# A change to a kernel

A Trainium2 kernel in raw Bass. Each change is traced through the code before it is run; then its result is given, and at the end why.

## The inputs

From the reference program:

~~~python
kernel_name = 'mk_gnn_resnorm_d2_gnn_r32_9b8321'
~~~

The reference program's inputs, by name, type and shape:

~~~text
x: float32 [3125, 128]
src: int32 [103125]
dst: int32 [103125]
edge_type_8: int32 [103125]
edge_weight: float32 [103125]
L0_gnn_conv_w: float32 [3, 128, 128]
L0_gnn_conv_b: float32 [3, 128]
L0_gnn_lin_w: float32 [128, 512]
L0_gnn_lin_b: float32 [128]
L1_gnn_bases: float32 [4, 128, 128]
L1_gnn_w_comp: float32 [8, 4]
~~~

## The kernel

This version passes the check below. Parts that the changes do not touch are left out, as marked.

~~~python
import concourse.bass as bass
from concourse import mybir
from contextlib import ExitStack
def build_program(nc, x, src, dst, etype, eweight, conv_w, conv_b, lin_w, lin_b, bases, w_comp, out):
    fp32, bf16 = mybir.dt.float32, mybir.dt.bfloat16
    i32, u32 = mybir.dt.int32, mybir.dt.uint32
    ALU = mybir.AluOpType
    ACT = mybir.ActivationFunctionType
    AX = mybir.AxisListType
    ds = bass.ds
    P = 128
    N, D = x.shape
    E = src.shape[0]
    LAYERS = conv_w.shape[0]
    RELS, NB = w_comp.shape
    BLK = 125
    NBLK = N // BLK
    ROWL = E // BLK
    TILES = -(-E // P)
    TPB = 33
    BT = 3
# ... lines 22 to 30 stand in the diff
    PAIRS = DH * DN // 2
    DC = TS + TS % 2
    EC = DC + PAIRS
# ... lines 34 to 40 stand in the diff
    QW = BW * NBLK
    WIN = 256
# ... lines 43 to 46 left out
    NSMP = E // SSTEP // BLK
    GRP = 4
    GN = GRP * BW
    NGRP = -(-(N // BW) // GRP)
    CH = 480
# ... lines 52 to 54 left out
    CW = [CH] * (NCH - 1) + [N - CH * (NCH - 1)]
# ... lines 56 to 60 left out
    WN = 48
    WBACK = 21
    LO = [P * j // TPB - WBACK for j in range(TPB)]
# ... lines 64 to 69 left out
    with ctx:
# ... lines 71 to 74 left out
        ps = ctx.enter_context(nc.psum_tensor("ps", [P, 8, 512], fp32))
        arena = sb("arena", [P, ADJ], bf16)
        hT = sb("hT", [P, N], fp32)
        dinv_all = sb("dinv_all", [P, N], fp32)
# ... lines 79 to 83 left out
        ident = sb("ident", [P, P], fp32)
# ... lines 85 to 96 left out
        def carve(byte, cols, dt, size):
            return arena[:, byte // 2:(byte + cols * size) // 2].bitcast(dt)
# ... lines 99 to 131 left out
        wposf = sb("wposf", [P, PG], fp32)
        wpos = sb("wpos", [P, PG], u32)
# ... lines 134 to 137 left out
                for a in range(2)] for s in range(SLOTS // 2)]
# ... lines 139 to 162 stand in the diff
        aggf = carve(120640, NB * P, fp32, 4).rearrange("p (b n) -> p b n", b=NB)
        aggD = carve(122688, NB * DN, fp32, 4).rearrange("p (b n) -> p b n", b=NB)
# ... lines 165 to 170 left out
        idxg = carve(124448, TPB, u32, 4)
        iota_w = carve(124608, CODES, fp32, 4)
        iota_l = carve(145280, BLK, fp32, 4)
        ystage = carve(125312, 2 * D, fp32, 4).rearrange("p (s d) -> p s d", s=2)
        ystageD = carve(126336, 2 * D, fp32, 4).rearrange("p (s d) -> p s d", s=2)
        gat = carve(127360, TPB * D, fp32, 4).rearrange("p (j d) -> p j d", j=TPB)
# ... lines 177 to 183 stand in the diff
        H4 = 12544
        g_h = [carve(H4 * l, N, fp32, 4) for l in range(LAYERS)]
        g_hs = carve(H4 * 3, N, fp32, 4)
        g_iota = carve(H4 * 4, N, fp32, 4)
        g_hot = carve(H4 * 5, N, fp32, 4)
        G0 = H4 * 6
        g_dst, g_src, g_w, g_ty = [carve(G0 + 3328 * a, TILES, dt, 4) for a, dt in enumerate((fp32, u32, fp32, fp32))]
# ... lines 191 to 250 left out
        s_back = [sem(f"reloaded{r}") for r in range(6)]
# ... lines 252 to 258 left out
        s_x1r = sem("x1_rows_loaded")
# ... lines 260 to 267 left out
        s_wjob = sem("node_windows_transposed")
        s_wev = sem("node_windows_copied")
        s_rel = sem("coefficients_of_layer_done")
        s_abs = sem("distances_ready")
        s_ho = sem("source_onehots_ready")
        s_md = sem("dense_moving_ready")
        s_sb = sem("quad_built")
        s_se = sem("quad_copied")
        s_dp = sem("dense_product_done")
        s_da = sem("dense_sum_copied")
        s_df = sem("dense_transformed")
        s_dv = sem("dense_variance")
        s_dsq = sem("dense_std")
        s_dy = sem("dense_normalised")
        s_dout = sem("dense_stored")
# ... lines 283 to 291 left out
        s_fv = sem("chunk_variance")
        s_fs = sem("chunk_std")
        s_y = sem("chunk_normalised")
        s_out = sem("chunk_stored")
# ... lines 296 to 325 left out
        def cover(j):
            need = min(N, (j + 1) * UBT * BLK)
# ... lines 328 to 333 stand in the diff
        GC = UBT * BLK
        GW = [min(N, GC * (c + 1)) - GC * c for c in range(NUB)]
        PASSES = 1 + LAYERS + NB
        def general_sp(sp):
# ... lines 338 to 342 left out
            sp.dma_start(g_bases[:, :, :], bases.rearrange("b i o -> i b o")).then_inc(e_ld, 16)
            sp.dma_start(g_linb[:, :], lin_b.rearrange("(o d) -> o d", o=1).broadcast_to([P, D])).then_inc(e_ld, 16)
# ... lines 345 to 353 left out
        def general_pool(pool):
            pool.wait_ge(s_x1d, 16 * NUB)
            nc.gpsimd.iota(g_iota[:, :], pattern=[[1, N]], base=0, channel_multiplier=0, allow_small_or_imprecise_dtypes=True).then_inc(e_io, 1)
# ... lines 357 to 371 left out
        def general_act(act):
            act.wait_ge(e_mm, TILES + 1)
            for c in range(NUB):
                ins = nc.scalar.activation(dinv_all[:, GC * c:GC * c + GW[c]], ps[:, c, 0:GW[c]], ACT.Sqrt, bias=onesf[:, 0:1])
# ... lines 376 to 395 left out
            def onehots(p):
                with dve.Fori(0, TILES) as t:
                    dve.wait_ge(e_mm, t + ((TILES + 1) * p + 1))
                    if p > 0:
                        V.tensor_copy(g_idx1[:, 0:1], g_src[:, ds(t, 1)]).then_inc(e_idx, 1)
                    if p <= LAYERS:
                        V.tensor_scalar(g_hot[:, :], g_iota[:, :], g_dst[:, ds(t, 1)], None, ALU.is_equal).then_inc(e_hot, 1)
                    else:
                        co = g_coef[:, ds(t, 1), p - 1 - LAYERS]
                        V.tensor_scalar(g_hot[:, :], g_iota[:, :], g_dst[:, ds(t, 1)], co, ALU.is_equal, ALU.mult).then_inc(e_hot, 1)
                dve.wait_ge(e_mm, (TILES + 1) * (p + 1))
# ... lines 407 to 463 left out
        def general_pe(pe):
# ... lines 465 to 508 left out
            for b in range(NB):
# ... lines 510 to 514 left out
                for j in range(NUB):
                    pe.wait_ge(e_lc, NUB * (1 + b) + j)
                    for q, s in enumerate(blocks_of(j)):
                        last = T.matmul(ps[0:BLK, 7, D * q:D * (q + 1)], g_hs[:, BLK * s:BLK * (s + 1)], g_bases[:, b, :], start=True, stop=True)
                    last.then_inc(e_lin, 1)
        @block.sync
        def _(sp):
# ... lines 522 to 532 left out
            sp.dma_start(compB[:, :], w_comp.rearrange("(o r) b -> o (r b)", o=1).broadcast_to([P, RELS * NB])).then_inc(s_wl, 16)
# ... lines 534 to 542 left out
            with nc.allow_non_contiguous_dma(reason="a column per row block"):
                sp.dma_start(dinv_col[0:BLK, :], dinv_d[0:N].rearrange("(s p) -> p s", p=BLK)).then_inc(s_dinvl, 16)
            sp.dma_start(dinv_all[:, :], dinv_d[0:N].rearrange("(o n) -> o n", o=1).broadcast_to([P, N])).then_inc(s_dinva, 16)
# ... lines 546 to 553 left out
            sp.dma_start(h_old[0], hT[:, :]).then_inc(s_hs, 16)
            A0 = NCH * (LAYERS - 1)
# ... lines 556 to 572 stand in the diff
                sp.dma_start(x1_d[b0 * BLK:b1 * BLK, :].rearrange("(s p) d -> p s d", p=BLK), xb[0:BLK, b0:b1, :]).then_inc(s_x1d, 16)
            FULL = P * (NCHK - 1)
            out_v = out[0:FULL, :].rearrange("(s p) d -> s p d", p=P)
            sp.wait_ge(s_flag, 1)
            covered = sp.value_load(flag[0:1, 0:1], min_val=0, max_val=1)
            with sp.If(covered == 1):
                sp.wait_ge(s_x1d, 16 * NUB)
# ... lines 580 to 595 stand in the diff
                sp.wait_ge(s_dout, 16 * DH)
# ... lines 597 to 674 left out
        def _(act):
# ... lines 676 to 695 left out
            for a in range(2):
                for q in range(3):
# ... lines 698 to 700 left out
                    for bb in range(nb):
                        ins = nc.scalar.copy(o[:, bb, :, :], ps[:, n % 7, 256 * bb:256 * bb + 256].rearrange("p (h g) -> p h g", h=2))
# ... lines 703 to 711 left out
            def write_block(c, i, slot):
# ... lines 713 to 715 left out
                at = i * (2 * GN) + slot * GN
                nc.scalar.copy(region[:, :, at:at + GN], ps[:, 3 + k % SLOTS, 0:GN * NBLK].rearrange("p (n s) -> p s n", s=NBLK), saturate=False).then_inc(s_ach, 1)
                counts = ps[:, 3 + k % SLOTS, 0:GN * NBLK]
                nc.scalar.activation(above[k % SLOTS], counts, ACT.Relu, bias=minus7[:, 0:1], accum_out=over[:, k:k + 1]).then_inc(s_adj, 1)
            def parts(l, t):
                if t < NUB:
                    b0, nb = blocks_of(t)[0], len(blocks_of(t))
                    act.wait_ge(s_uf, NUB * l + t + 1)
                    nc.scalar.copy(u[0:BLK, b0:b0 + nb, 0, :], work[0:BLK, t % 3, 0:nb * D].rearrange("p (s d) -> p s d", d=D)).then_inc(s_hi, 1)
                if 0 < t <= NUB:
                    b0, nb = blocks_of(t - 1)[0], len(blocks_of(t - 1))
                    act.wait_ge(s_r1, NUB * l + t)
                    nc.scalar.copy(u[0:BLK, b0:b0 + nb, 1, :], work[0:BLK, (t - 1) % 3, 0:nb * D].rearrange("p (s d) -> p s d", d=D)).then_inc(s_mid, 1)
# ... lines 729 to 747 left out
            for l in range(1, LAYERS):
                for t in range(NUB + 1):
# ... lines 750 to 757 stand in the diff
                if j < NUB:
                    b0, nb = blocks_of(j)[0], len(blocks_of(j))
                    act.wait_ge(s_var, j + 1)
                    nc.scalar.activation(rstd[0:BLK, b0:b0 + nb], mv[0:BLK, b0:b0 + nb, 1], ACT.Sqrt, bias=epst[0:BLK, 0:1]).then_inc(s_std, 1)
                if j > 0:
                    b0, nb = blocks_of(j - 1)[0], len(blocks_of(j - 1))
                    act.wait_ge(s_shift, j)
                    for q in range(b0, b0 + nb):
                        ins = nc.scalar.activation(xb[0:BLK, q, :], xb[0:BLK, q, :], ACT.Identity, bias=shift[0:BLK, q:q + 1], scale=rstd[0:BLK, q:q + 1])
                        ins.then_inc(s_x1, 1) if q == b0 + nb - 1 else ins.then_inc(s_ach, 1)
            act.wait_ge(s_flag, 1)
            covered = act.value_load(flag[0:1, 0:1], min_val=0, max_val=1)
            with act.If(covered == 1):
                act.wait_ge(s_zero, 4)
# ... lines 772 to 790 stand in the diff
                        else:
                            ins.then_inc(s_ach, 1)
                def root(c):
                    act.wait_ge(s_fv, c + 1)
                    nc.scalar.activation(fst[:, 8:9], fst[:, 7:8], ACT.Sqrt, bias=epst[:, 0:1]).then_inc(s_fs, 1)
                def root_dense(h):
                    act.wait_ge(s_dv, h + 1)
                    nc.scalar.activation(fstD[0:DN, 8:9], fstD[0:DN, 7:8], ACT.Sqrt, bias=epst[0:DN, 0:1]).then_inc(s_dsq, 1)
# ... lines 799 to 828 stand in the diff
                root_dense(DH - 1)
                root(NCHK - 1)
# ... lines 831 to 833 left out
        def _(dve):
            chain = [0]
            def link(ins):
                chain[0] = chain[0] + 1
                ins.then_inc(s_vch, 1)
                dve.wait_ge(s_vch, chain[0])
            def rolled(lo, hi, links, body):
                start = chain[0]
                with dve.Fori(lo, hi) as i:
                    chain[0] = (i - lo) * links + start
                    body(i)
                chain[0] = start + links * (hi - lo)
# ... lines 846 to 907 left out
            def onehots(k, pair, first, groups=2):
                if not first:
                    dve.wait_ge(s_blk, k - (SLOTS - 2))
                for a in range(2):
                    w = (P, QW)[a]
                    codes = sT[a][:, ds(k * 8, 8 * groups)].rearrange("p (j t) -> p j t", t=2)
                    V.tensor_tensor(hot[pair][a][:, 0:GRP * groups, 0:w, :], iota_v[:, None, 0:w, :].broadcast_to([P, GRP * groups, w, 2]),
                                    codes[:, :, None, :].broadcast_to([P, GRP * groups, w, 2]), ALU.is_equal).then_inc(s_hot, 1)
            def scaled(l, t):
# ... lines 917 to 920 left out
                bank = BANK0[t] if l == 0 else 5 + t % 3
# ... lines 922 to 941 left out
            def post(l, c):
                w, at = CW[c], CH * c
# ... lines 944 to 947 left out
                V.tensor_tensor(z, ps[:, agg_bank(l, c), 0:w], dinv_all[:, at:at + w], ALU.mult).then_inc(s_rd, 1)
                dve.wait_ge(s_rd, 2 * NCH * l + 2 * c + 1)
                V.tensor_scalar(m, z, b, 0.0, ALU.add, ALU.min).then_inc(s_rd, 1)
                dve.wait_ge(s_rd, 2 * NCH * l + 2 * c + 2)
                link(V.tensor_scalar(z, z, b, 0.0, ALU.add, ALU.max))
                link(V.tensor_tensor(h, h, z, ALU.add))
                dve.wait_ge(s_exp, NCH * l + c + 1)
# ... lines 955 to 967 stand in the diff
                        ins = V.scalar_tensor_tensor(cb, relw, s, cb, ALU.mult, ALU.add)
                    if r == RELS - 1 and b == NB - 1:
                        ins.then_inc(s_rel, 1)
                        dve.wait_ge(s_rel, 2 if dense else 1)
                    else:
                        link(ins)
            def windows():
                dve.wait_ge(s_wev, 4)
                dve.wait_ge(s_nid, 1)
                link(V.tensor_tensor(dstD[:, :], dstD[:, :], nodeD[:, :], ALU.subtract))
                link(V.tensor_scalar(insD[:, :], dstD[:, :], 0.0, None, ALU.is_ge))
                link(V.scalar_tensor_tensor(insD[:, :], dstD[:, :], 2.0, insD[:, :], ALU.is_lt, ALU.mult, accum_out=totals[:, 3:4]))
                link(V.tensor_tensor(wE[:, DC:EC], wE[:, DC:EC], insD[:, :], ALU.mult))
                link(V.tensor_scalar(srcHi[:, :], nloD[:, :], 0.5, 1.0 / BLK, ALU.add, ALU.mult))
# ... lines 982 to 988 stand in the diff
                if i == 1:
# ... lines 990 to 1015 left out
            dve.wait_ge(s_back[1], 48)
# ... lines 1017 to 1024 left out
            for c in range(NCH):
                post(L, c)
                if c == 0:
                    windows()
                    V.tensor_scalar(totals[:, 2:3], excess[:, :], 0.0, float(E) / P, ALU.is_equal, ALU.mult).then_inc(s_tot, 1)
                if c == 3:
                    dve.wait_ge(s_totp, 1)
                    link(V.tensor_scalar(flagf[0:1, 0:3], ps[0:1, 7, 0:3], float(E), None, ALU.is_equal))
# ... lines 1033 to 1043 stand in the diff
                    b0, nb = blocks_of(t)[0], len(blocks_of(t))
                    dve.wait_ge(s_lin, t + 1)
                    y = xb[0:BLK, b0:b0 + nb, :]
                    link(V.tensor_tensor(y, ps[0:BLK, 5 + t % 3, 0:nb * D].rearrange("p (s d) -> p s d", d=D), y, ALU.add))
                    for q in range(nb):
                        link(V.bn_stats(bnst[0:BLK, q, 0:6], xb[0:BLK, b0 + q, :]))
                    for q in range(nb):
                        ins = V.bn_aggr(mv[0:BLK, b0 + q, :], bnst[0:BLK, q, 0:6])
                        ins.then_inc(s_var, 1) if q == nb - 1 else link(ins)
                    dve.wait_ge(s_var, t + 1)
                if t > 0:
                    b0, nb = blocks_of(t - 1)[0], len(blocks_of(t - 1))
                    dve.wait_ge(s_std, t)
                    link(V.reciprocal(rstd[0:BLK, b0:b0 + nb], rstd[0:BLK, b0:b0 + nb]))
# ... lines 1058 to 1064 stand in the diff
            with dve.If(covered == 1):
                def indices(c, g, count=TPB):
                    a, w = GB[g], min(count, GB[g + 1]) - GB[g]
                    if w > 0:
                        V.tensor_copy(idxg[:, a:a + w], srcI[:, ds(c * TPB + a, w)]).then_inc(s_idx, 1)
# ... lines 1070 to 1072 left out
                def moving(c, q, head, n=BT):
                    if q >= MS:
                        dve.wait_ge(s_mu, c * TB + (q - MS + 1))
                    elif not head and q < TB % MS:
                        dve.wait_ge(s_mu, c * TB - (TB % MS - 1 - q))
# ... lines 1078 to 1094 stand in the diff
                def fold(c, batches=TB):
                    dve.wait_ge(s_mu, c * TB + batches)
                    link(V.tensor_tensor(acc[:, :], ps[:, 0, 0:NB * P], carry[:, :], ALU.add))
                    V.tensor_copy(carry[:, :], ps[:, 1, 0:NB * P]).then_inc(s_fold, 1)
                    dve.wait_ge(s_fold, c + 1)
                def stats(c):
# ... lines 1101 to 1105 left out
                    V.bn_aggr(fst[:, 6:8], fst[:, 0:6]).then_inc(s_fv, 1)
                def stats_dense(h):
                    dve.wait_ge(s_df, h + 1)
                    yv = ystageD[0:DN, 1, :]
                    link(V.tensor_tensor(yv, ps[0:DN, 3, 0:D], x1rD[0:DN, ds(h, 1), :].rearrange("p s d -> p (s d)"), ALU.add))
                    link(V.bn_stats(fstD[0:DN, 0:6], yv))
                    V.memset(fstD[0:DN, 10:11], 0.0)
                    V.bn_aggr(fstD[0:DN, 6:8], fstD[0:DN, 0:6]).then_inc(s_dv, 1)
                def norm_dense(h, first):
                    dve.wait_ge(s_dsq, h + 1)
                    link(V.reciprocal(fstD[0:DN, 9:10], fstD[0:DN, 8:9]))
                    if not first:
                        dve.wait_ge(s_dout, h * 16)
                    V.tensor_scalar(ystageD[0:DN, 0, :], ystageD[0:DN, 1, :], fstD[0:DN, 6:7], fstD[0:DN, 9:10], ALU.subtract, ALU.mult).then_inc(s_dy, 1)
                    dve.wait_ge(s_dy, h + 1)
                def norm(c, first):
                    dve.wait_ge(s_fs, c + 1)
                    link(V.reciprocal(fst[:, 9:10], fst[:, 8:9]))
                    if not first:
                        dve.wait_ge(s_out, c * 16)
# ... lines 1126 to 1164 stand in the diff
                norm_dense(DH - 1, False)
                stats(NCHK - 1)
                norm(NCHK - 1, False)
# ... lines 1168 to 1171 left out
        def _(pe):
            T = nc.tensor
            pe.wait_ge(s_const, 6)
            pe.wait_ge(s_cmp, NSMP)
            for b in range(UB):
                for k in range(NSMP):
                    last = T.matmul(ps[:, 7, b:b + 1], cmp[0:BLK, k, P * b:P * (b + 1)], ones[0:BLK, 0:1], start=(k == 0), stop=(k == NSMP - 1))
            last.then_inc(s_cnt, 1)
            n = 0
            def job(parts):
# ... lines 1182 to 1184 left out
                for o0, o1, src_ap, rows in parts:
                    last = T.transpose(ps[0:src_ap.shape[1], n % 7, o0:o1], src_ap, ident[0:rows, 0:rows])
                last.then_inc(s_job, 1)
# ... lines 1188 to 1234 left out
            def rows(l, c, s, first=False, end=False):
                for k in range(3):
                    last = one_row(l, c, s, k, first, end)
                return last
            def own_loops(l, c):
                lo, end = CH * c, CH * c + CW[c]
                while lo < end:
# ... lines 1242 to 1246 left out
                    lo = hi
# ... lines 1248 to 1276 left out
            for s in range(NBLK - 1):
# ... lines 1278 to 1283 stand in the diff
                for j in range(NUB):
                    pe.wait_ge(s_h, l * NCH + (cover(j) - NCH))
                    if j >= 3:
                        pe.wait_ge(s_uf, NUB * l + j - 2)
# ... lines 1288 to 1303 stand in the diff
                    for s in range(NBLK - 1):
                        if c == 0 and s % UBT == 0:
                            pe.wait_ge(s_u, NUB * l + s // UBT + 1)
                        rows(l, c, s, first=(s == 0))
# ... lines 1308 to 1310 left out
                    rows(l, c, NBLK - 1, end=True).then_inc(s_agg, 1)
# ... lines 1312 to 1318 stand in the diff
                    pe.wait_ge(s_var, j - 2)
                for q, s in enumerate(blocks_of(j)):
                    for k in range(LAYERS + 1):
                        hk = h_old[k] if k < LAYERS else hT
                        last = T.matmul(ps[0:BLK, 5 + j % 3, D * q:D * (q + 1)], hk[:, BLK * s:BLK * (s + 1)], linT[:, k, :],
                                        start=(k == 0), stop=(k == LAYERS))
                last.then_inc(s_lin, 1)
            pe.wait_ge(s_flag, 1)
            covered = pe.value_load(flag[0:1, 0:1], min_val=0, max_val=1)
            with pe.If(covered == 1):
                pe.wait_ge(s_zero, 4)
                pe.wait_ge(s_x1, NUB)
                def tile(c, j, count):
                    q = j // BT
                    if j % BT == 0:
                        pe.wait_ge(s_g[q], c * (16 * BT) + 16 * min(BT, count - j))
# ... lines 1335 to 1337 left out
                    for bank, a, b in cuts:
                        if a >= b:
                            continue
                        o = ps[:, bank, 0:NB * P].rearrange("p (b n) -> p b n", b=NB)[:, :, a + off[bank]:b + off[bank]]
                        last = T.matmul(o, gat[:, j, :], mov[:, q % MS, j % BT, :, a - LO[j]:b - LO[j]], start=False, stop=False, skip_group_check=True)
# ... lines 1343 to 1352 stand in the diff
                                        movD[:, k % 2, i, :, :].rearrange("p b v -> p (b v)"), start=True, stop=True)
                    last.then_inc(s_sb, 1)
                def dense(s, half):
                    last = T.matmul(ps[:, 5, 0:NB * DN].rearrange("p (b n) -> p b n", b=NB), xb[0:BLK, s, :],
# ... lines 1357 to 1401 stand in the diff
        'L0_gnn_lin_b', 'L1_gnn_bases', 'L1_gnn_w_comp']
# ... lines 1403 to 1421 left out
~~~

## The check

Each version is built for the chip and then run in the instruction-level simulator with its race detector on. The run must end, and the outputs must be finite and agree with the reference within bounds. A version can fail by a data race, a semaphore race, a deadlock, NaN or inf, wrong values, a read of memory that it has not written, or a refusal by the build. The simulator fills memory that was never written with NaN and refuses most reads of bytes that still belong to an earlier tile.

## Change 1, to the kernel above

~~~diff
--- before.py
+++ after.py
@@ -22,9 +22,9 @@
     TB = TPB // BT
     GB = [0, 12, 24, TPB]
     DN = 64
-    DH = 16
+    NCHK = 13
+    DH = 2 * (NCHK - 1)
     SN = N - DN * DH
-    NCHK = -(-SN // P)
     LNODES = SN - P * (NCHK - 1)
     LTILES = -(-(LNODES * TPB) // P) + 6
     TS = TPB * (NCHK - 1) + LTILES
@@ -34,7 +34,8 @@
     QD = 8
     CODES = 2 * NBLK
     PG = PAIRS // P
-    assert NCHK == DH + 1 and DN == 8 * QD and PAIRS == P * PG
+    QC = 2 * QD
+    assert NCHK == -(-SN // P) and DN == 8 * QD and PAIRS == P * PG
     PADN = 4095
     assert N == NBLK * BLK and E == ROWL * BLK and 0 < LNODES <= P
     BW = 5
@@ -139,24 +140,25 @@
         iota_v = uflat[:, 2560:2560 + 2 * P].rearrange("p (v t) -> p v t", t=2)
         over = uflat[:, 2560 + 2 * P:2560 + 2 * P + 2 * NGRP].bitcast(fp32)
         above = [arena[:, 74000 // 2 + 500 * s:74000 // 2 + 500 * (s + 1)] for s in range(SLOTS)]
-        RB = CH * NBLK * 2
-        h_old = [carve(RB * l, N, fp32, 4) for l in range(LAYERS)]
-        basesS = carve(12544, NB * D, fp32, 4).rearrange("p (b d) -> p b d", b=NB)
-        srcI = carve(14592, TS, u32, 4)
-        dl = carve(16800, TS, fp32, 4)
-        hiD = carve(19008, PAIRS, fp32, 4)
-        nloD = carve(21056, PAIRS, fp32, 4)
-        rawD = [carve((48000, 50048, 52096, 56576)[a], PAIRS, dt, 4).rearrange("p (g e) -> p g e", g=PG) for a, dt in enumerate((i32, i32, i32, fp32))]
-        rawDf = [carve((48000, 50048, 52096, 56576)[a], PAIRS, fp32, 4).rearrange("p (g e) -> p g e", g=PG) for a in range(4)]
-        tyE = carve(RB + 12544, EC, fp32, 4)
-        wE = carve(RB + 16800, EC, fp32, 4)
-        linbB = carve(RB + 21056, D, fp32, 4)
-        nodeD = carve(RB + 21568, PAIRS, fp32, 4)
-        dstD = hiD
+        h_old = [carve(at, N, fp32, 4) for at in (0, 18944, 48000)]
+        basesS = carve(94016, NB * D, fp32, 4).rearrange("p (b d) -> p b d", b=NB)
+        srcI = carve(12544, TS, u32, 4)
+        dl = carve(14208, TS, fp32, 4)
+        nloD = carve(15872, PAIRS, fp32, 4)
+        hiD = carve(90880, PAIRS, fp32, 4)
+        RAWD = (48000, 51072, 60544, 63616)
+        rawD = [carve(RAWD[a], PAIRS, dt, 4).rearrange("p (g e) -> p g e", g=PG) for a, dt in enumerate((i32, i32, i32, fp32))]
+        rawDf = [carve(RAWD[a], PAIRS, fp32, 4).rearrange("p (g e) -> p g e", g=PG) for a in range(4)]
+        tyE = carve(31456, EC, fp32, 4)
+        wE = carve(36192, EC, fp32, 4)
+        linbB = carve(40928, D, fp32, 4)
+        nodeD = carve(41440, PAIRS, fp32, 4)
+        dstD = carve(44512, PAIRS, fp32, 4)
         insD = carve(78592, PAIRS, fp32, 4)
-        srcHi = carve(80640, PAIRS, fp32, 4)
-        coef = carve(2 * RB + 12544, NB * EC, fp32, 4).rearrange("p (b t) -> p b t", b=NB)
-        sD = [carve(at, DN * NB * NBLK, fp32, 4).rearrange("p (m n) -> p m n", n=DN) for at in (23104, 78144)]
+        srcHi = carve(81664, PAIRS, fp32, 4)
+        coefS = carve(71840, NB * DC, fp32, 4).rearrange("p (b t) -> p b t", b=NB)
+        coefD = carve(78592, NB * PAIRS, fp32, 4).rearrange("p (b t) -> p b t", b=NB)
+        sD = [carve(at, DN * NB * NBLK, fp32, 4).rearrange("p (m n) -> p m n", n=DN) for at in (18944, 44544)]
         xb = carve(103744, NBLK * D, fp32, 4).rearrange("p (s d) -> p s d", s=NBLK)
         acc = carve(116544, NB * P, fp32, 4)
         carry = carve(118592, NB * P, fp32, 4)
@@ -177,7 +179,7 @@
         zeros = arena[:, 144256 // 2:144256 // 2 + 512]
         x1r = carve(0, NCHK * D, fp32, 4).rearrange("p (s d) -> p s d", s=NCHK)
         x1rD = dinv_all[:, 0:DH * D].rearrange("p (s d) -> p s d", s=DH)
-        hotD = dinv_all[:, DH * D:DH * D + 8 * BLK].rearrange("p (s i v) -> p s i v", s=2, i=4)
+        hotD = carve(96128, 8 * BLK, fp32, 4).rearrange("p (s i v) -> p s i v", s=2, i=4)
         MS = 4
         mov = hT[:, 0:MS * BT * NB * WN].rearrange("p (s i b w) -> p s i b w", s=MS, i=BT, b=NB)
         movD = u[:, :, :, :].rearrange("p s k d -> p (s k d)")[:, 0:2 * 8 * NB * CODES].bitcast(fp32).rearrange("p (s i b w) -> p s i b w", s=2, i=4, b=NB)
@@ -328,6 +330,9 @@
             return -(-need // CH)
         def blocks_of(j):
             return range(UBT * j, min(NBLK, UBT * (j + 1)))
+        def three(a):
+            bank, n = (1, 1, 5, 5)[a], PAIRS // 3
+            return ps[:, bank:bank + 3, n * (a % 2):n * (a % 2) + n]
         def agg_bank(l, c):
             return c % 3 if l == 0 else c % 5
         block = ctx.enter_context(nc.Block())
@@ -556,17 +561,17 @@
             sp.wait_ge(s_edst, 80)
             sp.dma_start(srcI[:, :], edge_d[1][:, 0:TS]).then_inc(s_back[0], 16)
             sp.dma_start(dl[:, :], edge_d[0][:, 0:TS]).then_inc(s_back[0], 16)
-            sp.dma_start(basesS[:, :, :], bases.rearrange("b i o -> i b o")).then_inc(s_back[0], 16)
             sp.dma_start(wE[:, 0:DC], edge_d[3][:, 0:DC]).then_inc(s_back[1], 16)
             sp.dma_start(tyE[:, 0:DC], edge_d[2][:, 0:DC]).then_inc(s_back[1], 16)
             sp.dma_start(linbB[:, :], lin_b.rearrange("(o d) -> o d", o=1).broadcast_to([P, D])).then_inc(s_back[1], 16)
             for l in range(1, LAYERS):
                 sp.wait_ge(s_h, NCH * l)
                 if l == LAYERS - 1:
-                    sp.wait_ge(s_wjob, 4)
+                    sp.wait_ge(s_wjob, 2)
                 sp.dma_start(h_old[l], hT[:, :]).then_inc(s_hs, 16)
             sp.wait_ge(s_agg, A0 + 4)
             sp.dma_start(xb[0:BLK], x.rearrange("(s p) d -> p s d", p=BLK)).then_inc(s_back[4], 16)
+            sp.dma_start(basesS[:, :, :], bases.rearrange("b i o -> i b o")).then_inc(s_back[4], 16)
             for j in range(NUB):
                 b0, b1 = blocks_of(j)[0], blocks_of(j)[-1] + 1
                 sp.wait_ge(s_x1, j + 1)
@@ -580,16 +585,14 @@
                 sp.dma_start(x1r[:, 0:NCHK - 1, :], x1_d[0:FULL, :].rearrange("(s p) d -> p s d", p=P)).then_inc(s_x1r, 16)
                 sp.dma_start(x1r[0:LNODES, NCHK - 1, :], x1_d[FULL:SN, :]).then_inc(s_x1r, 16)
                 sp.dma_start(x1rD[0:DN], x1_d[SN:N, :].rearrange("(s p) d -> p s d", p=DN)).then_inc(s_x1r, 16)
-                sp.wait_ge(s_y, 1)
-                sp.dma_start(out[0:P, :], ystage[:, 0, :]).then_inc(s_out, 16)
                 out_w = out[SN:N, :].rearrange("(s p) d -> s p d", p=DN)
-                with sp.Fori(1, NCHK - 1) as c:
-                    sp.wait_ge(s_dy, c)
-                    sp.dma_start(out_w[ds(c - 1, 1), :, :].rearrange("s p d -> (s p) d"), ystageD[0:DN, 0, :]).then_inc(s_dout, 16)
-                    sp.wait_ge(s_y, c + 1)
-                    sp.dma_start(out_v[ds(c, 1), :, :].rearrange("s p d -> (s p) d"), ystage[:, 0, :]).then_inc(s_out, 16)
-                sp.wait_ge(s_dy, DH)
-                sp.dma_start(out[N - DN:N, :], ystageD[0:DN, 0, :]).then_inc(s_dout, 16)
+                with sp.Fori(1, NCHK) as c:
+                    sp.wait_ge(s_dy, c * 2 - 1)
+                    sp.dma_start(out_w[ds(c * 2 - 2, 1), :, :].rearrange("s p d -> (s p) d"), ystageD[0:DN, 0, :]).then_inc(s_dout, 16)
+                    sp.wait_ge(s_y, c)
+                    sp.dma_start(out_v[ds(c - 1, 1), :, :].rearrange("s p d -> (s p) d"), ystage[:, 0, :]).then_inc(s_out, 16)
+                    sp.wait_ge(s_dy, c * 2)
+                    sp.dma_start(out_w[ds(c * 2 - 1, 1), :, :].rearrange("s p d -> (s p) d"), ystageD[0:DN, 0, :]).then_inc(s_dout, 16)
                 sp.wait_ge(s_y, NCHK)
                 sp.dma_start(out[FULL:SN, :], ystage[0:LNODES, 0, :]).then_inc(s_out, 16)
                 sp.wait_ge(s_out, 16 * NCHK)
@@ -750,8 +753,8 @@
                     parts(l, t)
                 if l == LAYERS - 1:
                     for a, o in enumerate((dstD, nloD, tyE[:, DC:EC], wE[:, DC:EC])):
-                        act.wait_ge(s_wjob, a + 1)
-                        nc.scalar.copy(o, ps[:, 1 + a, 0:PAIRS]).then_inc(s_wev, 1)
+                        act.wait_ge(s_wjob, a // 2 * 2 + 2)
+                        nc.scalar.copy(o.rearrange("p (k n) -> p k n", k=3), three(a)).then_inc(s_wev, 1)
                 for c in range(NCH):
                     exps(l, c)
             for j in range(NUB + 1):
@@ -772,19 +775,19 @@
                 nc.scalar.copy(ps[:, 4, 0:CODES], iota_w[:, :]).then_inc(s_iw, 1)
                 def onehots(c, k):
                     for i in range(4):
-                        ins = nc.scalar.activation(hotD[:, k % 2, i, :], iota_l[:, :], ACT.Abs, bias=nloD[:, ds(c * (4 * QD) + (4 * k + i), 1)])
+                        ins = nc.scalar.activation(hotD[:, k % 2, i, :], iota_l[:, :], ACT.Abs, bias=nloD[:, ds(c * (4 * QC) + (4 * k + i), 1)])
                         if i == 3:
                             ins.then_inc(s_abs, 1)
                         else:
                             ins.then_inc(s_ach, 1)
-                    act.wait_ge(s_abs, c * QD + (k + 1))
+                    act.wait_ge(s_abs, c * QC + (k + 1))
                     hq = hotD[:, k % 2, :, :].rearrange("p i v -> p (i v)")
                     nc.scalar.activation(hq, hq, ACT.Relu, bias=onesf[:, 0:1], scale=-1.0).then_inc(s_ho, 1)
-                def evict(c, k, half):
-                    act.wait_ge(s_sb, c * QD + (k + 1))
+                def evict(c, k):
+                    act.wait_ge(s_sb, c * QC + (k + 1))
                     for w in range(2):
-                        at = 8 * k + 4 * w
-                        o = sD[half][0:BLK, :, at:at + 4].rearrange("p m (n t) -> p m n t", t=2)
+                        at = 8 * (k % QD) + 4 * w
+                        o = sD[k // QD][0:BLK, :, at:at + 4].rearrange("p m (n t) -> p m n t", t=2)
                         ins = nc.scalar.copy(o, ps[0:BLK, 6 + w, 0:2 * NB * CODES].rearrange("p (n m t) -> p m n t", n=2, t=2))
                         if w == 1:
                             ins.then_inc(s_se, 1)
@@ -799,30 +802,30 @@
                 def copy_dense(h):
                     act.wait_ge(s_dp, h + 1)
                     nc.scalar.copy(aggD[:, :, :].rearrange("p b n -> p (b n)"), ps[:, 5, 0:NB * DN]).then_inc(s_da, 1)
-                def chunk(c, rank, half, following=True):
-                    for k in range(QD):
-                        if k == 0 and rank >= 2:
-                            act.wait_ge(s_dp, c - 1)
-                        evict(c, k, half)
-                        if k < QD - 2:
+                def chunk(c, first, following=True):
+                    for k in range(QC):
+                        if k == 0 and not first:
+                            copy_dense(c * 2 - 2)
+                        if k == QD and not first:
+                            copy_dense(c * 2 - 1)
+                        evict(c, k)
+                        if k < QC - 2:
                             onehots(c, k + 2)
                         elif following:
-                            onehots(c + 1, k + 2 - QD)
-                        if k == 0 and rank >= 2:
-                            root_dense(c - 2)
-                        if k == 4 and rank >= 1:
+                            onehots(c + 1, k + 2 - QC)
+                        if k == 3 and not first:
+                            root_dense(c * 2 - 2)
+                        if k == 8 and not first:
                             root(c - 1)
-                        if k == 6 and rank >= 1:
-                            copy_dense(c - 1)
+                        if k == 12 and not first:
+                            root_dense(c * 2 - 1)
                 onehots(0, 0)
                 onehots(0, 1)
-                chunk(0, 0, 0)
-                chunk(1, 1, 1)
-                with act.Fori(1, DH // 2 - 1) as i:
-                    chunk(i * 2, 2, 0)
-                    chunk(i * 2 + 1, 2, 1)
-                chunk(DH - 2, 2, 0)
-                chunk(DH - 1, 2, 1, following=False)
+                chunk(0, True)
+                with act.Fori(1, NCHK - 2) as c:
+                    chunk(c, False)
+                chunk(NCHK - 2, False, following=False)
+                copy_dense(DH - 2)
                 root_dense(DH - 2)
                 root(NCHK - 2)
                 copy_dense(DH - 1)
@@ -955,13 +958,13 @@
                 V.scalar_tensor_tensor(h, m, -1.0, h, ALU.add, ALU.add).then_inc(s_h, 1)
                 dve.wait_ge(s_h, NCH * l + c + 1)
             def relation(r, dense):
-                lo, n, k = (DC, PAIRS, 1) if dense else (0, DC, 2)
-                part = lambda v: v.rearrange("p (k n) -> p k n", k=k)
-                relw = ps[:, 5:5 + k, 0:n // k]
+                lo, n, coef = (DC, PAIRS, coefD) if dense else (0, DC, coefS)
+                part = lambda v: v.rearrange("p (k n) -> p k n", k=2)
+                relw = ps[:, 5:7, 0:n // 2]
                 link(V.scalar_tensor_tensor(relw, part(tyE[:, lo:lo + n]), float(r), part(wE[:, lo:lo + n]), ALU.is_equal, ALU.mult))
                 for b in range(NB):
                     s = compB[:, r * NB + b:r * NB + b + 1]
-                    cb = part(coef[:, b, lo:lo + n])
+                    cb = part(coef[:, b, :])
                     if r == 0:
                         ins = V.tensor_scalar(cb, relw, s, None, ALU.mult)
                     else:
@@ -982,7 +985,6 @@
                 link(V.tensor_scalar(srcHi[:, :], srcHi[:, :], -0.5, MAGIC, ALU.add, ALU.add))
                 link(V.tensor_scalar(srcHi[:, :], srcHi[:, :], MAGIC, None, ALU.subtract))
                 link(V.scalar_tensor_tensor(nloD[:, :], srcHi[:, :], float(BLK), nloD[:, :], ALU.mult, ALU.subtract))
-                link(V.scalar_tensor_tensor(hiD[:, :], srcHi[:, :], 2.0, dstD[:, :], ALU.mult, ALU.add))
                 link(V.tensor_tensor(totals[:, 1:2], totals[:, 1:2], totals[:, 3:4], ALU.add))
             for i in range(GPC // 2):
                 onehots(2 * i, i % 2, i < 2)
@@ -1033,11 +1035,13 @@
                     link(V.tensor_tensor(flagf[0:1, 0:1], flagf[0:1, 0:1], flagf[0:1, 1:2], ALU.mult))
                     link(V.tensor_tensor(flagf[0:1, 0:1], flagf[0:1, 0:1], flagf[0:1, 2:3], ALU.mult))
                     V.tensor_copy(flag[0:1, 0:1], flagf[0:1, 0:1]).then_inc(s_flag, 1)
+                if c == 1:
+                    link(V.scalar_tensor_tensor(hiD[:, :], srcHi[:, :], 2.0, dstD[:, :], ALU.mult, ALU.add))
                 if 1 <= c <= RELS // 2:
                     relation(2 * c - 2, True)
                     relation(2 * c - 1, True)
                 if c == RELS // 2 + 1:
-                    dve.wait_ge(s_back[4], 16)
+                    dve.wait_ge(s_back[4], 32)
                     link(V.tensor_tensor(xb[0:BLK], xb[0:BLK], linbB[0:BLK, None, :].broadcast_to([BLK, NBLK, D]), ALU.add))
             for t in range(NUB + 1):
                 if t < NUB:
@@ -1058,7 +1062,7 @@
                     V.scalar_tensor_tensor(shift[0:BLK, b0:b0 + nb], mv[0:BLK, b0:b0 + nb, 0], -1.0, rstd[0:BLK, b0:b0 + nb],
                                            ALU.mult, ALU.mult).then_inc(s_shift, 1)
             dve.wait_ge(s_x1, NUB)
-            dve.wait_ge(s_back[0], 48)
+            dve.wait_ge(s_back[0], 32)
             before = chain[0]
             dve.wait_ge(s_flag, 1)
             covered = dve.value_load(flag[0:1, 0:1], min_val=0, max_val=1)
@@ -1078,17 +1082,17 @@
                     for i in range(n):
                         ins = V.scalar_tensor_tensor(mov[:, q % MS, i, :, :], ps[:, 4:5, 0:WN].broadcast_to([P, NB, WN]),
                                                      dl[:, ds(c * TPB + (BT * q + i), 1)],
-                                                     coef[:, :, ds(c * TPB + (BT * q + i), 1)].broadcast_to([P, NB, WN]),
+                                                     coefS[:, :, ds(c * TPB + (BT * q + i), 1)].broadcast_to([P, NB, WN]),
                                                      ALU.is_equal, ALU.mult)
                         if i == n - 1:
                             ins.then_inc(s_m, 1)
                 def quad(c, k, head):
                     if not head or k >= 2:
-                        dve.wait_ge(s_sb, c * QD + (k - 1))
+                        dve.wait_ge(s_sb, c * QC + (k - 1))
                     for i in range(4):
                         ins = V.scalar_tensor_tensor(movD[:, k % 2, i, :, :], ps[:, 4:5, 0:CODES].broadcast_to([P, NB, CODES]),
-                                                     hiD[:, ds(c * (4 * QD) + (4 * k + i), 1)],
-                                                     coef[:, :, ds(c * (4 * QD) + (DC + 4 * k + i), 1)].broadcast_to([P, NB, CODES]),
+                                                     hiD[:, ds(c * (4 * QC) + (4 * k + i), 1)],
+                                                     coefD[:, :, ds(c * (4 * QC) + (4 * k + i), 1)].broadcast_to([P, NB, CODES]),
                                                      ALU.is_equal, ALU.mult)
                         if i == 3:
                             ins.then_inc(s_md, 1)
@@ -1126,39 +1130,42 @@
                     V.tensor_scalar(ystage[:, 0, :], ystage[:, 1, :], fst[:, 6:7], fst[:, 9:10], ALU.subtract, ALU.mult).then_inc(s_y, 1)
                     dve.wait_ge(s_y, c + 1)
                 def chunk(c, rank, count=TPB, following=TPB):
-                    at_stats, at_norm = (7, 9) if count == TPB else (6, 6)
+                    full = count == TPB
                     for q in range(-(-count // BT)):
+                        if q == 0 and full:
+                            quad(c, 0, rank == 0)
                         moving(c, q, rank == 0, min(BT, count - BT * q))
-                        if count == TPB:
-                            for k in range(QD):
-                                if (4 * k + 3) // BT == q:
-                                    quad(c, k, rank == 0)
                         if q == 0 and rank >= 1:
                             indices(c, 1, count)
-                        if q == 1 and rank >= 1:
                             fold(c - 1)
                             indices(c, 2, count)
-                        if q == 2 and rank >= 2:
-                            stats_dense(c - 2)
+                        if full:
+                            for k in range(1, QC):
+                                if (2 * k - 1) // BT == q:
+                                    quad(c, k, rank == 0)
                         if q == 3 and rank >= 1:
+                            stats_dense(c * 2 - 2)
+                        if q == 4 and rank >= 1:
                             dve.wait_ge(s_mu, c * TB + 2)
                             V.tensor_tensor(aggf[:, :, :].rearrange("p b n -> p (b n)"), ps[:, 2, 0:NB * P], acc[:, :], ALU.add).then_inc(s_af, 1)
-                        if q == 5 and rank >= 2:
-                            norm_dense(c - 2, rank == 2)
-                        if q == at_stats and rank >= 1:
-                            if rank == 1:
-                                dve.wait_ge(s_x1r, 48)
+                        if q == 5 and rank >= 1:
+                            norm_dense(c * 2 - 2, rank == 1)
+                        if q == 6 and rank >= 1:
                             stats(c - 1)
-                        if q == at_norm and rank >= 1:
+                        if q == (8 if full else 6) and rank >= 1:
                             norm(c - 1, rank == 1)
                         if q == 7:
                             indices(c + 1, 0, following)
+                        if q == 9 and rank >= 1:
+                            stats_dense(c * 2 - 1)
+                        if q == 10 and rank >= 1:
+                            norm_dense(c * 2 - 1, False)
                 chunk(0, 0)
+                dve.wait_ge(s_x1r, 48)
                 chunk(1, 1)
-                chunk(2, 2)
-                rolled(3, NCHK - 2, 7, lambda c: chunk(c, 3))
-                chunk(NCHK - 2, 3, following=LTILES)
-                chunk(NCHK - 1, 3, count=LTILES, following=0)
+                rolled(2, NCHK - 2, 10, lambda c: chunk(c, 2))
+                chunk(NCHK - 2, 2, following=LTILES)
+                chunk(NCHK - 1, 2, count=LTILES, following=0)
                 fold(NCHK - 1, -(-LTILES // BT))
                 V.tensor_copy(aggf[:, :, :].rearrange("p b n -> p (b n)"), acc[:, :]).then_inc(s_af, 1)
                 stats_dense(DH - 1)
@@ -1278,6 +1285,11 @@
                 rows(0, NCH - 1, s, first=(s == 0))
             own_loops(0, NCH - 1)
             rows(0, NCH - 1, NBLK - 1, end=True).then_inc(s_agg, 1)
+            def node_windows(turn):
+                for a in (2 * turn, 2 * turn + 1):
+                    for g in range(PG):
+                        last = T.transpose(three(a)[:, g // 2, P * (g % 2):P * (g % 2) + P], rawDf[a][:, g, :], ident[:, :])
+                    last.then_inc(s_wjob, 1)
             for l in range(1, LAYERS):
                 if l > 1:
                     pe.wait_ge(s_rel, l - 1)
@@ -1288,16 +1300,15 @@
                     products(l, j)
                 if l == LAYERS - 1:
                     pe.wait_ge(s_wflt, 3)
-                    for a in range(4):
-                        for g in range(PG):
-                            last = T.transpose(ps[:, 1 + a, P * g:P * (g + 1)], rawDf[a][:, g, :], ident[:, :])
-                        last.then_inc(s_wjob, 1)
+                    node_windows(0)
                 for c in range(NCH):
                     if l == LAYERS - 1 and c == 1:
-                        pe.wait_ge(s_wev, 4)
+                        node_windows(1)
+                        pe.wait_ge(s_wev, 2)
                     if c >= 5:
                         pe.wait_ge(s_rd, 2 * NCH * l + 2 * (c - 5) + 1)
                     if l == LAYERS - 1 and c == 3:
+                        pe.wait_ge(s_wev, 4)
                         pe.wait_ge(s_tot, 3)
                         pe.wait_ge(s_dl, 1)
                         T.matmul(ps[0:1, 7, 0:3], onesf[:, 0:1], totals[:, 0:3], start=True, stop=True).then_inc(s_totp, 1)
@@ -1312,7 +1323,8 @@
             pe.wait_ge(s_flag, 1)
             pe.wait_ge(s_rel, LAYERS - 1)
             pe.wait_ge(s_hs, 16 * LAYERS + 16)
-            pe.wait_ge(s_back[0], 48)
+            pe.wait_ge(s_back[0], 32)
+            pe.wait_ge(s_back[4], 32)
             for j in range(NUB):
                 pe.wait_ge(s_h, NCH * (LAYERS - 1) + cover(j))
                 if j >= 3:
@@ -1343,10 +1355,10 @@
                     if j % BT == BT - 1 or j == count - 1:
                         last.then_inc(s_mu, 1)
                 def quad(c, k, head):
-                    pe.wait_ge(s_ho, c * QD + (k + 1))
-                    pe.wait_ge(s_md, c * QD + (k + 1))
+                    pe.wait_ge(s_ho, c * QC + (k + 1))
+                    pe.wait_ge(s_md, c * QC + (k + 1))
                     if not head or k >= 1:
-                        pe.wait_ge(s_se, c * QD + k)
+                        pe.wait_ge(s_se, c * QC + k)
                     for i in range(4):
                         at = NB * CODES * (i % 2)
                         last = T.matmul(ps[0:BLK, 6 + i // 2, at:at + NB * CODES], hotD[:, k % 2, i, :],
@@ -1357,45 +1369,64 @@
                                     sD[half][0:BLK].rearrange("p (b v) n -> p b v n", b=NB)[:, :, s, :], start=(s == 0), stop=(s == NBLK - 1))
                     if s == NBLK - 1:
                         last.then_inc(s_dp, 1)
-                def finish(c, rank):
+                def finish(c):
                     pe.wait_ge(s_af, c + 1)
-                    if rank >= 2:
-                        pe.wait_ge(s_dv, c)
                     for b in range(NB):
                         last = T.matmul(ps[:, 3, 0:D], aggf[:, b, :], basesS[:, b, :], start=(b == 0), stop=(b == NB - 1))
                     last.then_inc(s_fin, 1)
                 def finish_dense(h):
                     pe.wait_ge(s_da, h + 1)
-                    pe.wait_ge(s_fv, h + 1)
                     for b in range(NB):
                         last = T.matmul(ps[0:DN, 3, 0:D], aggD[:, b, :], basesS[:, b, :], start=(b == 0), stop=(b == NB - 1))
                     last.then_inc(s_df, 1)
-                def chunk(c, rank, half, count=TPB):
+                def chunk(c, rank, count=TPB):
+                    full = count == TPB
+                    if full:
+                        quad(c, 0, rank == 0)
                     if rank >= 1:
+                        pe.wait_ge(s_se, c * QC)
+                        pe.wait_ge(s_da, c * 2 - 1)
+                        for s in range(4):
+                            dense(s, 1)
                         pe.wait_ge(s_fold, c)
                     for bank in (2, 0, 1):
                         T.matmul(ps[:, bank, 0:NB * P], zeros[:, 0:P], zeros[:, 0:NB * P], start=True, stop=False, skip_group_check=True)
                     for j in range(count):
                         tile(c, j, count)
                         if rank >= 1:
-                            if j == 4:
-                                pe.wait_ge(s_se, c * QD)
-                            for s in ((j - 4,) if count == TPB else (2 * j - 8, 2 * j - 7)):
+                            if j == 1:
+                                if rank >= 2:
+                                    pe.wait_ge(s_dv, c * 2 - 2)
+                                finish_dense(c * 2 - 2)
+                            for s in (2 * j, 2 * j + 1):
+                                if 4 <= s < NBLK:
+                                    dense(s, 1)
+                            if j == 13:
+                                pe.wait_ge(s_dv, c * 2 - 1)
+                                finish(c - 1)
+                            if j == 20:
+                                pe.wait_ge(s_fv, c)
+                                finish_dense(c * 2 - 1)
+                        if full:
+                            if j % 2 == 1 and j < 2 * QC - 1:
+                                quad(c, (j + 1) // 2, rank == 0)
+                            if j == 16:
+                                pe.wait_ge(s_se, c * QC + QD)
+                                if rank >= 1:
+                                    pe.wait_ge(s_da, c * 2)
+                            for s in (2 * j - 32, 2 * j - 31):
                                 if 0 <= s < NBLK:
-                                    dense(s, 1 - half)
-                        if count == TPB and j % 4 == 3 and j // 4 < QD:
-                            quad(c, j // 4, rank == 0)
-                        if j == 14 and rank >= 1:
-                            finish(c - 1, rank)
-                    if rank >= 1:
-                        finish_dense(c - 1)
-                chunk(0, 0, 0)
-                chunk(1, 1, 1)
-                with pe.Fori(1, DH // 2) as i:
-                    chunk(i * 2, 2, 0)
-                    chunk(i * 2 + 1, 2, 1)
-                chunk(NCHK - 1, 2, 0, LTILES)
-                finish(NCHK - 1, 2)
+                                    dense(s, 0)
+                    if not full:
+                        pe.wait_ge(s_fv, c)
+                        finish_dense(c * 2 - 1)
+                chunk(0, 0)
+                chunk(1, 1)
+                with pe.Fori(2, NCHK - 1) as c:
+                    chunk(c, 2)
+                chunk(NCHK - 1, 2, LTILES)
+                pe.wait_ge(s_dv, DH)
+                finish(NCHK - 1)
             with pe.Else():
                 general_pe(pe)
 _INS = ['x', 'src', 'dst', 'edge_type_8', 'edge_weight', 'L0_gnn_conv_w', 'L0_gnn_conv_b', 'L0_gnn_lin_w',
~~~

### Trace

1. Hunks in order.
- NCHK=13, DH=24, QC=16; new assert.
- Arena re-carved: h_old, basesS, srcI, dl, nloD, hiD, rawD, tyE, wE, dstD, srcHi, coefS, coefD, sD, hotD.
- `three(a)`: PSUM banks 1-3 or 5-7.
- SP: basesS moves to s_back[4]; s_wjob wait 4 to 2; output loop rewritten.
- ACT: window copies, evict, chunk.
- DVE: relation, hiD moved, s_back waits, chunk.
- PE: node_windows, finish, chunk.

2. Sizes. CODES=2*NBLK and bank 6 holds 2*NB*CODES ≤ 512. The aggf carve spans 2048 bytes, so NB=4, CODES ≤ 64. The xb carve spans 12800 = NBLK*D*4 and ystage 1024 = 2*D*4, so D=128, NBLK=25, N=3125. NB*CODES=200. SN=3125-1536=1589, ceil(1589/128)=13, the assert holds. LNODES=53, LTILES=14+6=20, TS=416, DC=416, PAIRS=768, PG=6, EC=1184. NCH=7; LAYERS=3 from the three h_old offsets.

3. Arena bytes. srcI 12544-14208, dl -15872, nloD -18944, h_old[1] 18944-31444, tyE 31456-36192, wE -40928, linbB -41440, nodeD -44512, dstD -47584. rawD 48000-54144 and 60544-66688; h_old[2] 48000-60500 overlaps only rawD[0,1], so `s_wjob, 2` suffices. coefS 71840-78496. coefD 78592-90880 overlays insD and srcHi (81664-84736). hiD 90880-93952, basesS 94016-96064, hotD 96128-100128. sD 18944-44544 and 44544-70144. No unintended overlap among these.

4. Is srcHi alive when hiD reads it? At c==1 the hiD link precedes `relation(0, True)`, which first overwrites coefD. The link closes it. Region size per chunk is CH*NBLK*2=24000 (the removed RB). hiD lies in 72000-96000, chunk 3's region, as do insD, srcHi and coefD. The passing code wrote insD and srcHi in `windows()` at c==0, so chunk 3's region would have to be free by then; that depends on the region rotation, whose lines are left out. basesS is loaded after `s_agg, A0 + 4`, which covers chunk 3. hotD is written after ACT's `exps` and s_x1 chain.

5. node_windows(0): a=0,1 write banks 1-3, `three(a)[:, g//2, ...]` with n=256, columns 0-255 and 256-511. ACT waits s_wjob 2 for both copies, so no read overlaps a transpose into banks 1-3. For a=2,3 it waits 4.

6. Do aggregation matmuls hit banks 1-3 before the copies end? agg_bank(2,c)=c%5. c=0 uses bank 0. c=1 waits `s_wev, 2`, then bank 1; banks 2 and 3 follow. Closed.

7. node_windows(1) writes banks 5-7 at the start of c==1, before `s_wev, 2`. Earlier users of banks 5-7: `products(l, j)` read by `scaled` at `5 + t % 3`. PE's c==0 rows wait `s_u, NUB*l + s//UBT + 1` for every unit, and s_u follows scaled through s_uf and the ACT parts; the increment line is left out. The other user is `relation`, which writes relw to `ps[:, 5:7]`. s_rel waits `2 if dense else 1`, so the sparse relation gives s_rel=1, and PE waits `s_rel, l - 1` = 1 at l=2 before products. The sparse relation is finished. The dense relation follows `windows()`, which waits `s_wev, 4`. The bank 7 totals matmul has the new `s_wev, 4`. Closed.

8. Deadlock around the windows? ACT waits s_wjob 4 before `exps(l, 0)`. PE reaches node_windows(1) after c==0 rows, which need s_u and not exps. DVE post(L,0) waits s_exp, then `windows()`. PE at c==3 waits s_tot 3, raised after windows. No cycle. relw is 2×384 ≤ 512 columns, and 2×208 for the sparse case.

9. s_back[0] now has two DMAs, waits are 32; s_back[4] has two, waits are 32. Full counts only.

10. Quads. PE: quad 0, then odd j<31 gives k=1..15 (j=1..29). DVE: k at q=(2k-1)//3, 0..9; TB=11. s_sb, s_se, s_md, s_ho reach 16 per chunk over 12 full chunks on all three engines: ACT 0, 1..10, 11; DVE 0, 1, 2..10, 11, tail 12; PE 0, 1, 2..11, tail 12. Links per rolled chunk: fold 1, stats_dense 2×2, norm_dense 1×2, norm 1, stats 2; total 10. The old count 1+2+1+1+stats=7 gives stats=2, agreeing.

11. sD reuse. evict(c,0) writes sD[0] after copy_dense(2c-2) waits s_dp 2c-1, the half-0 product of chunk c-1 (s=0..24 at j=16..28). evict(c,8) writes sD[1] after s_dp 2c, the half-1 product ending at j=12. PE quad(c,8) sits at j=15; quad(c,7) at j=13 needs s_se of k=6. No cycle. Dense half 0 at j=16 waits `s_se, c*QC+QD` and `s_da, c*2`, both reachable. Half 1 waits `s_se, c*QC` and `s_da, 2c-1`. Its s range is 0..3, then 4..24 from j=2..12. Bank 5 carries one group at a time.

12. aggD reuse. copy_dense(2c-1) overwrites aggD after s_dp 2c; finish_dense(2c-2) at j=1 precedes that matmul on PE, and the Trainium skill, "PSUM — Partial Sum Buffer", states that matmuls start and complete in program order. copy_dense(2c-2) waits s_dp 2c-1 from j=28, after finish_dense at j=20. Tail: ACT copy_dense(22), root_dense(22), root(11), copy_dense(23), root_dense(23), root(12). PE tail needs s_da 24 only after the loop. DVE tail: stats_dense(22) at q=3, norm at 5, stats and norm(11) at 6, fold(12, 7), stats_dense(23). Consistent.

13. Bank 3. finish_dense(2c-2) waits s_dv 2c-2, finish waits s_dv 2c-1, finish_dense(2c-1) waits s_fv c. In the tail, finish(12) waits s_dv 24. Every read precedes the next write.

14. Bank 2. DVE reads it at q==4 after `s_mu, c*TB+2`, that is tiles 0-5; tile 6 has LO=23-21=2, so bank 2 is complete. The next zeroing waits s_fold, later on DVE. aggf rewrite at q=4 of chunk c+1 follows s_mu after finish at j=13. The final aggf copy follows fold(12). Closed.

15. Deadlock across DVE and PE in a chunk? DVE q=0: quad 0, moving, fold, quad 1 waits s_sb c*QC only. PE needs s_fold c before tiles, given at q=0. DVE q=3: quads 5 and 6 (k=5: 9//3=3, k=6: 11//3=3) wait s_sb k-1, PE j ≤ 7; stats_dense needs j=1. ACT root_dense at k==3 waits s_dv 2c-1, after onehots(5). DVE quad 6 needs s_sb +5, PE quad 4 at j=7, needing s_se +4 (evict 3, before the root) and s_ho +5. Passes. k==8 root(c-1) needs stats at q=6, after quad 10 (19//3=6) needing s_sb +9, quad 8 with s_ho +9, done. finish at j=13 has s_af from q=4. k==12 root_dense needs q=9, after quads 14 and 15 (27//3, 29//3). Quad 15 waits s_sb +14, PE quad 13, which needs s_se +13 (evict 12, before the root) and s_ho +14 (onehots 13, at k=11). Passes with no slack.

16. ystageD slot 1: stats_dense rewrites yv after norm_dense's own s_dy wait. SP order dy 2c-1, y c, dy 2c matches DVE q=5, 8, 10; norm_dense(h) waits s_dout 16h, one DMA in flight. Final counts 24 and 13.

17. Weighing. No fault follows from the printed lines. The riskiest access is node_windows(1) into banks 5-7, closed by `pe.wait_ge(s_rel, l - 1)` and the s_u waits; next is hiD over the adjacency regions, whose release lines are left out. The forecast is a pass.

Verdict before the run: it passes the check (chance of passing: 57 in 100).

### Result

The version passed the check. It also gave the right result on a Trainium2 chip.

## Why change 1 passed

A near version failed with a data race:

~~~text
PsumBankConflict: PSUM bank conflict (core 0): Activation READ(ps) and the earlier PE WRITE(ps) both use PSUM bank 1, partitions 0-31, and nothing orders them: the earlier instruction is PE instruction #2680 and engine Activation is only synchronized with PE instructions through #2678.
Prior Instruction I-9851 :  PE Matmult out=[dt.float32@ps_set+896:[[4096, 128], [1, 128]]] in=[dt.float32@ident_set:[[128, 128], [1, 128]], dt.float32@arena_set+12896:[[39250, 128], [1, 128]]] start_tensor_calc=True stop_tensor_calc=True is_transpose=True tile_size=(128, 128) tile_position=(0, 0) 
[cut]
~~~

From that version to this one:

~~~diff
--- before.py
+++ after.py
@@ -754,5 +754,5 @@
                 if l == LAYERS - 1:
                     for a, o in enumerate((dstD, nloD, tyE[:, DC:EC], wE[:, DC:EC])):
-                        act.wait_ge(s_wjob, a + 1)
+                        act.wait_ge(s_wjob, a // 2 * 2 + 2)
                         nc.scalar.copy(o.rearrange("p (k n) -> p k n", k=3), three(a)).then_inc(s_wev, 1)
                 for c in range(NCH):
~~~

The new `three(a)` packs two windows into the same banks: a=0 takes columns 0-255 and a=1 columns 256-511 of banks 1-3. Windows 2 and 3 share banks 5-7 the same way. PE raises `s_wjob` once per window.

The rule comes from the Trainium skill, "PSUM — Partial Sum Buffer": two engines on one bank × quadrant collide even at disjoint columns, so the guard must go by bank × quadrant, not by column. The message agrees with it. `act.wait_ge(s_wjob, a // 2 * 2 + 2)` gives 2, 2, 4, 4, so ACT reads only after both windows of a bank set are written.

With `a + 1`, the copy of a=0 started at `s_wjob` 1. The write I-9851 goes to `ps_set+896`, which is 512+384: bank 1, column 384, so a=1, g=1. Its input `arena_set+12896` is byte 51584 = 51072+512, which is `rawDf[1]`, g=1. PE #2678 is likely the last transpose of a=0, and the unnamed ACT read is likely the `dstD` copy.

The original kernel also used `a + 1`. It was protected because each window had its own bank, `ps[:, 1 + a, ...]`. No chip run of the near version is shown; by the skill page, accesses that overlap in this way raise `PSUM_COLLISION`.

The trace in hindsight. The forecast was right. Step 5 decided it: "ACT waits s_wjob 2 for both copies". Step 17 ranked `node_windows(1)` as the riskiest access; the near version failed at the ACT wait instead. Of two statements elsewhere in the trace, one is not borne out in full by the printed lines and the other does not hold against them.

Step 7 says that PE's c==0 rows wait on `s_u` "for every unit". The printed loop is `for s in range(NBLK - 1)`, so it ends at block 23. A unit's blocks share one bank of 512 columns at D=128, so UBT is at most 4 and block 24 starts a unit of its own, whose wait is not printed.

Step 4 calls 72000-96000 "chunk 3's region". That map would put `xb` (103744-116544) in chunk 4's region, yet `xb` is loaded after `s_agg, A0 + 4`. It would also put most of `coefS` (71840-78496) in chunk 3's region, yet PE waits for the sparse relation, which writes `coefS`, before layer 2.

Several steps rested on left-out lines:
- Step 4: release of the adjacency regions. By its own map, basesS (94016-96064) runs 64 bytes past 96000, which was not examined.
- Step 7: the `s_u` increment.
- Step 9: whether the left-out lines hold other `s_back[4]` waits.
- Step 14: `cuts`.

The simulator pass reports no race at these places for these inputs. The chip run gave the right result, which does not prove ordering.

To carry over. When a change packs several PE outputs into shared PSUM banks, recount each reader's wait so that it covers every PE write into those banks that does not itself wait for that reader, not only the columns it reads.
